# A change to a kernel

A Trainium2 kernel in raw Bass. Each change is traced through the code before it is run; then its result is given, and at the end why.

## The inputs

From the reference program:

~~~python
kernel_name = 'mk_cond_resid_d2_seqx_r8_5a7c06'
~~~

The reference program's inputs, by name, type and shape:

~~~text
x: float32 [16, 128, 128]
cond_8: float32 [16, 8]
L0_cond_W_base: float32 [128, 128]
L0_cond_b_base: float32 [128]
L0_cond_As: float32 [8, 16, 128]
L0_cond_Bs: float32 [8, 128, 16]
L1_cond_skill_gate: float32 [8, 128, 512]
L1_cond_skill_up: float32 [8, 128, 512]
L1_cond_skill_down: float32 [8, 512, 128]
L1_cond_shared_gate: float32 [128, 512]
L1_cond_shared_up: float32 [128, 512]
L1_cond_shared_down: float32 [512, 128]
~~~

## The kernel

This version passes the check below. Lines that stand in the diff are not repeated here, as marked.

~~~python
from contextlib import ExitStack
import concourse.bass as bass
from concourse import mybir
F32 = mybir.dt.float32
F32R = mybir.dt.float32r
U32 = mybir.dt.uint32
I32 = mybir.dt.int32
ALU = mybir.AluOpType
ACT = mybir.ActivationFunctionType
LORA_SCALING = 2.0
GRAD_SCALE = 1.0 / 12.0
def lora_then_top2_moe(nc, x, cond, W_base, b_base, As, Bs, ex_gate, ex_up, ex_down,
                       sh_gate, sh_up, sh_down, out):
    B, S, H = x.shape
    E, _, I = ex_gate.shape
    R = As.shape[1]
    P = 128
    assert S == P and H == P and E * R == P and I == 512
    GB = I // S
    NG = B // GB
    NC = I // P
    SLOTS = 4
    RAW = 3 * I
    SPLIT = 2 * RAW
    G_HI, G_LO, U_HI, U_LO, DOWN = 0, I, 2 * I, 3 * I, 4 * I
    with ExitStack() as ctx:
        def sb(name, shape, dt=F32):
            return ctx.enter_context(nc.sbuf_tensor(name, shape, dt))
        def sem(name):
            return ctx.enter_context(nc.semaphore(name))
        cond_sb = sb("cond_sb", [B, E])
        a_sb = sb("a_sb", [P, H])
        b_nat = sb("b_nat", [H, E, R])
        w_nat = sb("w_nat", [H, H])
        bias = sb("bias", [H, 1])
        ident = sb("ident", [P, P])
        ones = sb("ones", [B, P])
        bT = sb("bT", [P, H])
        wT = sb("wT", [H, H])
        cond_er = sb("cond_er", [B, E, R])
        lora_s = sb("lora_s", [P, B])
        top8 = sb("top8", [B, 8])
        top_idx = sb("top_idx", [B, 8], U32)
        top_idxf = sb("top_idxf", [B, 2])
        rt = sb("rt", [B, 32])
        rdiag = sb("rdiag", [B, 4, B])
        wgt = sb("wgt", [P, 2, B])
        eidx = sb("eidx", [1, 2 * B], I32)
        xn = sb("xn", [P, B, H])
        xT = sb("xT", [P, B, S])
        sB = sb("sB", [P, 2, GB, H])
        work = sb("work", [P, 4, I])
        x1s = sb("x1s", [P, B, 2, S], F32R)
        s1T = sb("s1T", [P, I])
        raw_sh = sb("raw_sh", [P, RAW])
        raw_ex = sb("raw_ex", [P, SLOTS, RAW])
        wsh = sb("wsh", [P, SPLIT], F32R)
        wex = sb("wex", [P, E * SPLIT], F32R)
        hT_hi = sb("hT_hi", [P, 2, I], F32R)
        hT_lo = sb("hT_lo", [P, 2, I], F32R)
        xst = sb("xst", [P, 2, 2, S], F32R)
        def f32(ap):
            return ap.bitcast(F32)
        bank = [ctx.enter_context(nc.psum_tensor(f"bank{i}", [P, I], F32)) for i in range(8)]
        gate_ps = [bank[0], bank[2]]
        up_ps = [bank[1], bank[3]]
# ... lines 67 to 78 stand in the diff
        sB_ready = sem("sB_ready")
        xT_ps = sem("xT_ps")
        xT_ready = sem("xT_ready")
        delta_ps = sem("delta_ps")
        weff_ready = sem("weff_ready")
        x1_ps = sem("x1_ps")
        x1_ready = sem("x1_ready")
        x1hi_ready = sem("x1hi_ready")
# ... lines 87 to 92 stand in the diff
        ex_lo = sem("ex_lo")
        ex_dhi = sem("ex_dhi")
        ex_dlo = sem("ex_dlo")
        gate_done = sem("gate_done")
        up_done = sem("up_done")
        gelu_done = sem("gelu_done")
        h_done = sem("h_done")
        hT_done = sem("hT_done")
        hi_done = sem("hi_done")
        lo_done = sem("lo_done")
        down_done = sem("down_done")
        sum_done = sem("sum_done")
        sumT_done = sem("sumT_done")
        base_done = sem("base_done")
        xst_ready = sem("xst_ready")
        acc_done = sem("acc_done")
        out_ready = sem("out_ready")
        st_out = sem("st_out")
        gelu_sb = [work[:, 0, :], work[:, 1, :]]
        h_sb = [work[:, 2, :], work[:, 3, :]]
        base = xT
        def x1_hi(g):
            return x1s[:, bass.ds(g * GB, GB), 0, :]
        def x1_lo(g):
            return x1s[:, bass.ds(g * GB, GB), 1, :]
        NU = NG * NC
        NE = 2 * B
        block = ctx.enter_context(nc.Block())
        @block.sync
        def _(sp):
# ... lines 123 to 135 stand in the diff
                if e >= SLOTS:
                    sp.wait_ge(ex_lo, 2 * (e - SLOTS) + 2)
                    sp.wait_ge(ex_dlo, e - SLOTS + 1)
                slot = raw_ex[:, e % SLOTS, :]
                sp.dma_start(slot[:, 0:I], ex_gate[e]).then_inc(ld_ex[e % 2], 16)
                sp.dma_start(slot[:, I:2 * I], ex_up[e]).then_inc(ld_ex[e % 2], 16)
                sp.dma_start(slot[:, 2 * I:RAW].rearrange("p (c h) -> p c h", c=NC),
                             ex_down[e].rearrange("(c p) h -> p c h", p=P)).then_inc(ld_ex[e % 2], 16)
            with sp.Fori(0, B) as b:
                sp.wait_ge(out_ready, b + 1)
                sp.dma_start(out[bass.ds(b, 1)].rearrange("b s h -> s (b h)"),
                             base[:, bass.ds(b, 1), :].rearrange("p b h -> p (b h)")).then_inc(st_out, 16)
            sp.wait_ge(st_out, 16 * B)
        @block.gpsimd
        def _(pool):
            pool.memset(ident[:, :], 0.0).then_inc(ident_zero, 1)
            pool.memset(ones[:, :], 1.0).then_inc(consts, 1)
# ... lines 153 to 173 stand in the diff
                split_down(raw_ex[:, e % SLOTS, :], wex[:, e * SPLIT + DOWN:(e + 1) * SPLIT],
# ... lines 175 to 181 stand in the diff
            with pool.Fori(1, B // 2) as i:
                for j in range(2):
                    pool.wait_ge(up_done, 4 * i + (NU + 2 * j - 2))
                    stage(2 * i + j, j)
        @block.scalar
        def _(act):
            act.dma_start(b_nat[:, :, :], Bs.rearrange("e o r -> o e r")).then_inc(ld_b, 16)
            act.dma_start(a_sb[:, :], As.rearrange("e r c -> (e r) c")).then_inc(ld_a, 16)
            act.dma_start(bias[:, :], b_base.rearrange("(o a) -> o a", a=1)).then_inc(ld_bias, 16)
# ... lines 191 to 206 stand in the diff
                    act.wait_ge(h_done, t - 1)
                act.activation(gelu_sb[q], gate_ps[q][:, :], ACT.Gelu_apprx_tanh).then_inc(gelu_done, 1)
            def hi_shared(t, q):
                act.wait_ge(h_done, t + 1)
                if not (isinstance(t, int) and t < 2):
                    act.wait_ge(down_done, t - 1)
                act.copy(hT_hi[:, q, :], h_sb[q]).then_inc(hi_done, 1)
            def hi_expert(t, q):
                act.wait_ge(hT_done, t - (NU - 1))
                act.wait_ge(down_done, t - 1)
                act.copy(hT_hi[:, q, :], bank[6 + q][:, :]).then_inc(hi_done, 1)
            def split_hi(g, c):
                half = c % 2
                e = 2 * g + c // 2
                act.wait_ge(ld_ex[c // 2], 48 * g + 48)
                act.copy(wex[:, bass.ds(e * SPLIT + 2 * half * I, I)],
                         raw_ex[:, bass.ds(e % SLOTS, 1), half * I:(half + 1) * I].rearrange("p a n -> p (a n)")
                         ).then_inc(ex_hi, 1)
            def base_copy(g):
                act.wait_ge(sumT_done, g + 1)
                act.copy(base[:, bass.ds(g * GB, GB), :],
                         bank[5][:, :].rearrange("p (b s) -> p b s", b=GB)).then_inc(base_done, 1)
            def shared_group(g):
                for c in range(NC):
                    t = NC * g + c
                    gelu(t, c % 2)
# ... lines 233 to 238 stand in the diff
            with act.Fori(1, NG) as g:
                shared_group(g)
            for n in range(4):
                gelu(NU + n, n % 2)
                if n == 0:
# ... lines 244 to 255 stand in the diff
            dve.wait_ge(ld_cond, 16)
            dve.tensor_scalar(cond_er[:, :, :], cond_sb[:, :].rearrange("b (e a) -> b e a", a=1).to_broadcast([B, E, R]),
                              LORA_SCALING, None, ALU.mult).then_inc(cond_er_ready, 1)
            dve.max(top8[:, :], cond_sb[:, :]).then_inc(rt_step, 1)
# ... lines 260 to 321 stand in the diff
                if not (isinstance(t, int) and t < 2):
                    dve.wait_ge(lo_done, t - 1)
                dve.tensor_tensor(h_sb[q], up_ps[q][:, :], gelu_sb[q], ALU.mult).then_inc(h_done, 1)
            def h_expert(t, q, b, k):
                dve.wait_ge(up_done, t + 1)
                dve.wait_ge(gelu_done, t + 1)
                if isinstance(t, int) and t < NU + 2:
                    dve.wait_ge(lo_done, t - 1)
                dve.scalar_tensor_tensor(h_sb[q], up_ps[q][:, :], wgt[:, k, bass.ds(b, 1)], gelu_sb[q],
                                         ALU.mult, ALU.mult).then_inc(h_done, 1)
            def lo(t, q, src):
                dve.wait_ge(hi_done, t + 1)
                if not (isinstance(t, int) and t < 2):
                    dve.wait_ge(down_done, t - 1)
                dve.tensor_tensor(hT_lo[:, q, :], src, f32(hT_hi[:, q, :]), ALU.subtract).then_inc(lo_done, 1)
            def split_lo(g, c):
                half = c % 2
                e = 2 * g + c // 2
                dve.wait_ge(ex_hi, NC * g + (c + 1))
                dve.tensor_tensor(wex[:, bass.ds(e * SPLIT + (2 * half + 1) * I, I)],
                                  raw_ex[:, bass.ds(e % SLOTS, 1), half * I:(half + 1) * I].rearrange("p a n -> p (a n)"),
                                  f32(wex[:, bass.ds(e * SPLIT + 2 * half * I, I)]),
                                  ALU.subtract).then_inc(ex_lo, 1)
            def sum_group(g):
                dve.wait_ge(down_done, NC * g + NC)
                if not (isinstance(g, int) and g == 0):
                    dve.wait_ge(sumT_done, g)
                dve.tensor_tensor(s1T[:, :].rearrange("p (b s) -> p b s", b=GB),
                                  bank[4][:, :].rearrange("p (b s) -> p b s", b=GB),
                                  xn[:, bass.ds(g * GB, GB), :], ALU.add).then_inc(sum_done, 1)
            def shared_group(g):
                for c in range(NC):
                    t = NC * g + c
                    h_shared(t, c % 2)
                    if not (isinstance(t, int) and t == 0):
                        lo(t - 1, (c + 1) % 2, h_sb[(c + 1) % 2])
# ... lines 358 to 363 stand in the diff
                dve.tensor_tensor(of_b, bank[4 + j][:, 0:H], of_b, ALU.add).then_inc(acc_done, 1)
                dve.wait_ge(acc_done, b + 1)
                dve.tensor_tensor(of_b, bank[4 + j][:, H:2 * H], of_b, ALU.add).then_inc(out_ready, 1)
            shared_group(0)
            with dve.Fori(1, NG) as g:
                shared_group(g)
            dve.wait_ge(setup_sb, 5)
            for n in range(4):
                h_expert(NU + n, n % 2, n // 2, n % 2)
                if n == 0:
                    lo(NU - 1, 1, h_sb[1])
                else:
                    lo(NU + n - 1, (n + 1) % 2, bank[6 + (n + 1) % 2][:, :])
                if n == 1:
                    sum_group(NG - 1)
                if n == 3:
# ... lines 380 to 388 stand in the diff
                        result(2 * i, 0)
            lo(NU + NE - 1, 1, bank[7][:, :])
            result(B - 1, 1)
        @block.tensor
# ... lines 393 to 432 stand in the diff
                for first, ps, done in ((G_HI, gate_ps[q], gate_done), (U_HI, up_ps[q], up_done)):
                    w_hi = wsh[:, first + c * P:first + (c + 1) * P]
                    w_lo = wsh[:, first + I + c * P:first + I + (c + 1) * P]
                    pe.matmul(ps[:, :], w_hi, x1_hi(g), start=True, stop=False)
                    pe.matmul(ps[:, :], w_hi, x1_lo(g), start=False, stop=False)
                    pe.matmul(ps[:, :], w_lo, x1_hi(g), start=False, stop=True).then_inc(done, 1)
# ... lines 439 to 446 stand in the diff
                pe.matmul(bank[4][:, :], w_hi, hT_lo[:, q, :], start=False, stop=False)
                pe.matmul(bank[4][:, :], w_lo, hT_hi[:, q, :], start=False, stop=(c == NC - 1)
                          ).then_inc(down_done, 1)
            def sum_transposes(g):
                pe.wait_ge(sum_done, g + 1)
                if not (isinstance(g, int) and g == 0):
                    pe.wait_ge(base_done, g)
                for j in range(GB):
                    mm = pe.transpose(bank[5][:, j * H:(j + 1) * H], s1T[:, j * S:(j + 1) * S], ident[:, :])
                mm.then_inc(sumT_done, 1)
            def shared_group(g):
                first = isinstance(g, int) and g == 0
                for c in range(NC):
                    gate_up_shared(g, c)
                    if c >= 2:
                        down_shared(g, c - 2)
                    elif not first:
# ... lines 464 to 511 stand in the diff
                    down_shared(NG - 1, NC - 1)
# ... lines 513 to 527 stand in the diff
_OUTS = [((16, 128, 128), "float32")]
def kernel(**inputs):
    import numpy as _np
    import concourse.bacc as _bacc
    from concourse import mybir as _mybir
    from concourse.bass_utils import run_bass_kernel_spmd as _run
    nc = _bacc.Bacc("TRN2", target_bir_lowering=False, num_devices=1)
    arrays, args = {}, []
    for name in _INS:
        a = _np.ascontiguousarray(inputs[name])
        arrays[f"in_{name}_dram"] = a
        args.append(nc.dram_tensor(f"in_{name}_dram", a.shape, _mybir.dt.from_np(a.dtype), kind="ExternalInput").ap())
    for i, (shape, dtype) in enumerate(_OUTS):
        dt = _mybir.dt.from_np(_np.dtype(dtype))
        args.append(nc.dram_tensor(f"out_{i}_dram", shape, dt, kind="ExternalOutput").ap())
    lora_then_top2_moe(nc, *args)
    r = _run(nc, [arrays], core_ids=[0])
    return r.results[0]["out_0_dram"]
~~~

## The check

Each version is built for the chip and then run in the instruction-level simulator with its race detector on. The run must end, and the outputs must be finite and agree with the reference within bounds. A version can fail by a data race, a semaphore race, a deadlock, NaN or inf, wrong values, a read of memory that it has not written, or a refusal by the build. The simulator fills memory that was never written with NaN and refuses most reads of bytes that still belong to an earlier tile.

## Change 1, to the kernel above

~~~diff
--- before.py
+++ after.py
@@ -67,12 +67,15 @@
         ld_small = [sem(f"ld_{n}") for n in ("cond", "a", "b", "w", "bias")]
         ld_cond, ld_a, ld_b, ld_w, ld_bias = ld_small
         ld_x = [sem(f"ld_x{g}") for g in range(NG)]
-        ld_sh = sem("ld_sh")
+        ld_sh_gate = sem("ld_sh_gate")
+        ld_sh_up = sem("ld_sh_up")
+        ld_sh_down = sem("ld_sh_down")
         ld_ex = [sem("ld_ex_even"), sem("ld_ex_odd")]
         consts = sem("consts")
         ident_zero = sem("ident_zero")
         rt_step = sem("rt_step")
         exp_done = sem("exp_done")
+        gelu_table = sem("gelu_table")
         cond_er_ready = sem("cond_er_ready")
         setup_ps = sem("setup_ps")
         setup_sb = sem("setup_sb")
@@ -87,6 +90,7 @@
         x1lo_ready = sem("x1lo_ready")
         sh_hi = sem("sh_hi")
         sh_lo = sem("sh_lo")
+        sh_glo = sem("sh_glo")
         sh_dhi = sem("sh_dhi")
         sh_dlo = sem("sh_dlo")
         ex_hi = sem("ex_hi")
@@ -123,13 +127,16 @@
             sp.dma_start(cond_sb[:, :], cond).then_inc(ld_cond, 16)
             sp.dma_start(xn[:, 0:GB, :], x[0:GB].rearrange("b s h -> s b h")).then_inc(ld_x[0], 16)
             sp.dma_start(w_nat[:, :], W_base).then_inc(ld_w, 16)
-            for g in range(1, NG):
+            def load_x(g):
                 sp.dma_start(xn[:, g * GB:(g + 1) * GB, :],
                              x[g * GB:(g + 1) * GB].rearrange("b s h -> s b h")).then_inc(ld_x[g], 16)
-            sp.dma_start(raw_sh[:, 0:I], sh_gate).then_inc(ld_sh, 16)
-            sp.dma_start(raw_sh[:, I:2 * I], sh_up).then_inc(ld_sh, 16)
+            load_x(1)
+            sp.dma_start(raw_sh[:, 0:I], sh_gate).then_inc(ld_sh_gate, 16)
+            load_x(2)
+            sp.dma_start(raw_sh[:, I:2 * I], sh_up).then_inc(ld_sh_up, 16)
+            load_x(3)
             sp.dma_start(raw_sh[:, 2 * I:RAW].rearrange("p (c h) -> p c h", c=NC),
-                         sh_down.rearrange("(c p) h -> p c h", p=P)).then_inc(ld_sh, 16)
+                         sh_down.rearrange("(c p) h -> p c h", p=P)).then_inc(ld_sh_down, 16)
             for e in range(E):
                 if e >= 2:
                     sp.wait_ge(ld_ex[e % 2], 48 * (e // 2))
@@ -153,21 +160,15 @@
             pool.wait_ge(ident_zero, 1)
             pool.affine_select(out=ident[:, :], in_=ident[:, :], compare_op=ALU.not_equal, fill=1.0,
                                base=0, pattern=[[-1, P]], channel_multiplier=1).then_inc(consts, 1)
-            pool.wait_ge(setup_sb, 2)
-            for g in range(NG):
-                if g >= 2:
-                    pool.wait_ge(delta_ps, g - 1)
-                for j in range(GB):
-                    b = g * GB + j
-                    pool.tensor_scalar(sB[:, g % 2, j, :], bT[:, :], lora_s[:, b:b + 1], None,
-                                       ALU.mult).then_inc(sB_ready, 1)
             def split_down(raw, dst, hi_sem, lo_sem, n):
                 src = raw[:, 2 * I:RAW].rearrange("p (c h) -> p c h", c=NC)
                 d = dst.rearrange("p (c v h) -> p c v h", c=NC, v=2)
                 pool.tensor_copy(d[:, :, 0, :], src).then_inc(hi_sem, 1)
                 pool.wait_ge(hi_sem, n)
                 pool.tensor_tensor(d[:, :, 1, :], src, f32(d[:, :, 0, :]), ALU.subtract).then_inc(lo_sem, 1)
-            pool.wait_ge(ld_sh, 48)
+            pool.wait_ge(sh_hi, 1)
+            pool.tensor_tensor(wsh[:, I:2 * I], raw_sh[:, 0:I], f32(wsh[:, 0:I]), ALU.subtract).then_inc(sh_glo, 1)
+            pool.wait_ge(ld_sh_down, 16)
             split_down(raw_sh[:, :], wsh[:, DOWN:SPLIT], sh_dhi, sh_dlo, 1)
             for e in range(E):
                 pool.wait_ge(ld_ex[e % 2], 48 * (e // 2 + 1))
@@ -175,7 +176,7 @@
                            ex_dhi, ex_dlo, e + 1)
             def stage(b, j):
                 pool.tensor_copy(xst[:, j, :, :], f32(x1s[:, bass.ds(b, 1), :, :]).rearrange("p a v s -> p (a v) s")
-                                 ).then_inc(xst_ready, 1)
+                                 ).then_inc(xst_ready, 2)
             pool.wait_ge(x1lo_ready, NG)
             for j in range(2):
                 stage(j, j)
@@ -191,16 +192,25 @@
             act.wait_ge(rt_step, 3)
             act.activation(rt[:, 8:16], top8[:, :], ACT.Exp, bias=rt[:, 0:1],
                            accum_out=rt[:, 1:2]).then_inc(exp_done, 1)
-            for g in range(NG):
+            act.wait_ge(exp_done, 1)
+            act.activation(rt[:, 24:25], rt[:, 8:9], ACT.Gelu_apprx_tanh).then_inc(gelu_table, 1)
+            def copy_xT(g):
                 act.wait_ge(xT_ps, g + 1)
-                act.copy(xT[:, g * GB:(g + 1) * GB, :], bank[g][:, :].rearrange("p (b s) -> p b s", b=GB)
+                act.copy(xT[:, g * GB:(g + 1) * GB, :], bank[4 + g][:, :].rearrange("p (b s) -> p b s", b=GB)
                          ).then_inc(xT_ready, 1)
-            for g in range(NG):
-                if g < 2:
-                    act.wait_ge(ld_sh, 48)
-                    act.copy(wsh[:, 2 * g * I:(2 * g + 1) * I], raw_sh[:, g * I:(g + 1) * I]).then_inc(sh_hi, 1)
+            def split_x1_hi(g):
                 act.wait_ge(x1_ready, g + 1)
                 act.copy(x1_hi(g), xn[:, g * GB:(g + 1) * GB, :]).then_inc(x1hi_ready, 1)
+            copy_xT(0)
+            copy_xT(1)
+            act.wait_ge(ld_sh_gate, 16)
+            act.copy(wsh[:, 0:I], raw_sh[:, 0:I]).then_inc(sh_hi, 1)
+            copy_xT(2)
+            split_x1_hi(0)
+            act.wait_ge(ld_sh_up, 16)
+            act.copy(wsh[:, 2 * I:3 * I], raw_sh[:, I:2 * I]).then_inc(sh_hi, 1)
+            copy_xT(3)
+            split_x1_hi(1)
             def gelu(t, q):
                 act.wait_ge(gate_done, t + 1)
                 if not (isinstance(t, int) and t < 2):
@@ -233,6 +243,8 @@
                     if not (isinstance(t, int) and t == 0):
                         hi_shared(t - 1, (c + 1) % 2)
                     split_hi(g, c)
+                    if c < 2 and isinstance(g, int) and g == 0:
+                        split_x1_hi(2 + c)
                     if c == 3 and not (isinstance(g, int) and g == 0):
                         base_copy(g - 1)
             shared_group(0)
@@ -244,12 +256,12 @@
                     hi_shared(NU - 1, 1)
                 else:
                     hi_expert(NU + n - 1, (n + 1) % 2)
-                if n == 3:
+                if n == 2:
                     base_copy(NG - 1)
-            with act.Fori(1, B // 2) as i:
+            with act.Fori(4, NE - 3, 4) as n0:
                 for n in range(4):
-                    gelu(4 * i + (NU + n), n % 2)
-                    hi_expert(4 * i + (NU + n - 1), (n + 1) % 2)
+                    gelu(n0 + (NU + n), n % 2)
+                    hi_expert(n0 + (NU + n - 1), (n + 1) % 2)
             hi_expert(NU + NE - 1, 1)
         @block.vector
         def _(dve):
@@ -260,62 +272,87 @@
             dve.wait_ge(rt_step, 1)
             dve.max_index(top_idx[:, :], top8[:, :], cond_sb[:, :]).then_inc(rt_step, 1)
             dve.tensor_scalar(rt[:, 0:1], top8[:, 0:1], -1.0, None, ALU.mult).then_inc(rt_step, 1)
-            dve.wait_ge(exp_done, 1)
-            dve.reciprocal(rt[:, 2:3], rt[:, 1:2]).then_inc(rt_step, 1)
-            dve.wait_ge(rt_step, 4)
-            dve.tensor_scalar(rt[:, 16:18], rt[:, 8:10], rt[:, 2:3], None, ALU.mult).then_inc(rt_step, 1)
-            dve.wait_ge(rt_step, 5)
-            dve.tensor_tensor(rt[:, 3:4], rt[:, 16:17], rt[:, 17:18], ALU.add).then_inc(rt_step, 1)
-            dve.wait_ge(rt_step, 6)
-            dve.reciprocal(rt[:, 4:5], rt[:, 3:4]).then_inc(rt_step, 1)
-            dve.wait_ge(rt_step, 7)
-            dve.tensor_scalar(rt[:, 18:20], rt[:, 16:18], rt[:, 4:5], None, ALU.mult).then_inc(rt_step, 1)
-            dve.wait_ge(rt_step, 8)
-            dve.tensor_scalar(rt[:, 20:22], rt[:, 18:20], GRAD_SCALE, None, ALU.mult).then_inc(rt_step, 1)
-            dve.wait_ge(rt_step, 9)
-            dve.scalar_tensor_tensor(rt[:, 22:24], rt[:, 18:20], 1.0 - GRAD_SCALE, rt[:, 20:22],
-                                     ALU.mult, ALU.add).then_inc(rt_step, 1)
-            dve.tensor_copy(top_idxf[:, :], top_idx[:, 0:2]).then_inc(rt_step, 1)
-            dve.wait_ge(consts, 2)
-            dve.wait_ge(rt_step, 11)
-            for k in range(2):
-                dve.tensor_scalar(rdiag[:, k, :], ident[0:B, 0:B], rt[:, 22 + k:23 + k], None,
-                                  ALU.mult).then_inc(rt_step, 1)
-            for k in range(2):
-                dve.tensor_scalar(rdiag[:, 2 + k, :], ident[0:B, 0:B], top_idxf[:, k:k + 1], None,
-                                  ALU.mult).then_inc(rt_step, 1)
-            dve.wait_ge(setup_ps, 1)
-            dve.tensor_copy(lora_s[:, :], bank[6][:, 0:B]).then_inc(setup_sb, 1)
-            dve.wait_ge(setup_ps, 2)
-            dve.tensor_copy(bT[:, :], bank[4][:, 0:H]).then_inc(setup_sb, 1)
-            dve.wait_ge(setup_ps, 3)
-            dve.tensor_copy(wT[:, :], bank[5][:, 0:H]).then_inc(setup_sb, 1)
-            dve.wait_ge(setup_sb, 3)
-            for g in range(NG):
+            def rest_of_router():
+                dve.wait_ge(exp_done, 1)
+                dve.reciprocal(rt[:, 2:3], rt[:, 1:2]).then_inc(rt_step, 1)
+                dve.wait_ge(rt_step, 4)
+                dve.tensor_scalar(rt[:, 16:18], rt[:, 8:10], rt[:, 2:3], None, ALU.mult).then_inc(rt_step, 1)
+                dve.wait_ge(rt_step, 5)
+                dve.tensor_tensor(rt[:, 3:4], rt[:, 16:17], rt[:, 17:18], ALU.add).then_inc(rt_step, 1)
+                dve.wait_ge(rt_step, 6)
+                dve.reciprocal(rt[:, 4:5], rt[:, 3:4]).then_inc(rt_step, 1)
+                dve.wait_ge(rt_step, 7)
+                dve.tensor_scalar(rt[:, 18:20], rt[:, 16:18], rt[:, 4:5], None, ALU.mult).then_inc(rt_step, 1)
+                dve.wait_ge(rt_step, 8)
+                dve.tensor_scalar(rt[:, 20:22], rt[:, 18:20], GRAD_SCALE, None, ALU.mult).then_inc(rt_step, 1)
+                dve.wait_ge(rt_step, 9)
+                dve.scalar_tensor_tensor(rt[:, 22:24], rt[:, 18:20], 1.0 - GRAD_SCALE, rt[:, 20:22],
+                                         ALU.mult, ALU.add).then_inc(rt_step, 1)
+                dve.tensor_copy(top_idxf[:, :], top_idx[:, 0:2]).then_inc(rt_step, 1)
+                dve.wait_ge(consts, 2)
+                dve.wait_ge(rt_step, 11)
+                for k in range(2):
+                    dve.tensor_scalar(rdiag[:, k, :], ident[0:B, 0:B], rt[:, 22 + k:23 + k], None,
+                                      ALU.mult).then_inc(rt_step, 1)
+                for k in range(2):
+                    dve.tensor_scalar(rdiag[:, 2 + k, :], ident[0:B, 0:B], top_idxf[:, k:k + 1], float(SPLIT),
+                                      ALU.mult, ALU.mult).then_inc(rt_step, 1)
+            def scale_B(g):
+                if g >= 2:
+                    dve.wait_ge(delta_ps, g - 1)
+                dve.tensor_tensor(sB[:, g % 2, :, :],
+                                  bT[:, :].rearrange("p (a o) -> p a o", a=1).to_broadcast([P, GB, H]),
+                                  lora_s[:, g * GB:(g + 1) * GB].rearrange("p (b a) -> p b a", a=1)
+                                  .to_broadcast([P, GB, H]), ALU.mult).then_inc(sB_ready, 1)
+            def w_eff(g):
                 dve.wait_ge(delta_ps, g + 1)
                 dve.tensor_tensor(work[:, g, :].rearrange("p (b o) -> p b o", b=GB),
-                                  bank[4 + g][:, :].rearrange("p (b o) -> p b o", b=GB),
+                                  bank[g][:, :].rearrange("p (b o) -> p b o", b=GB),
                                   wT[:, :].rearrange("p (a o) -> p a o", a=1).to_broadcast([P, GB, H]),
                                   ALU.add).then_inc(weff_ready, 1)
-            dve.wait_ge(ld_bias, 16)
-            for g in range(NG):
+            def first_layer(g):
                 dve.wait_ge(x1_ps, g + 1)
                 dve.wait_ge(xT_ready, g + 1)
                 dve.scalar_tensor_tensor(xn[:, g * GB:(g + 1) * GB, :],
-                                         bank[g][:, :].rearrange("p (b s) -> p b s", b=GB), bias[:, 0:1],
+                                         bank[4 + g][:, :].rearrange("p (b s) -> p b s", b=GB), bias[:, 0:1],
                                          xT[:, g * GB:(g + 1) * GB, :], ALU.add, ALU.add).then_inc(x1_ready, 1)
-                if g < 2:
-                    dve.wait_ge(sh_hi, g + 1)
-                    dve.tensor_tensor(wsh[:, (2 * g + 1) * I:(2 * g + 2) * I], raw_sh[:, g * I:(g + 1) * I],
-                                      f32(wsh[:, 2 * g * I:(2 * g + 1) * I]), ALU.subtract).then_inc(sh_lo, 1)
+            def split_x1_lo(g):
                 dve.wait_ge(x1hi_ready, g + 1)
                 dve.tensor_tensor(x1_lo(g), xn[:, g * GB:(g + 1) * GB, :], f32(x1_hi(g)),
                                   ALU.subtract).then_inc(x1lo_ready, 1)
-            dve.wait_ge(setup_ps, 4)
-            dve.tensor_copy(wgt[:, :, :], bank[7][:, 0:2 * B].rearrange("p (k b) -> p k b", k=2)
-                            ).then_inc(setup_sb, 1)
-            dve.tensor_copy(eidx[:, :].rearrange("p (b k) -> p k b", k=2),
-                            bank[7][0:1, 2 * B:4 * B].rearrange("p (k b) -> p k b", k=2)).then_inc(setup_sb, 1)
+            dve.wait_ge(setup_ps, 1)
+            dve.tensor_copy(lora_s[:, :], bank[5][:, 0:B]).then_inc(setup_sb, 1)
+            dve.wait_ge(setup_ps, 2)
+            dve.tensor_copy(bT[:, :], bank[7][:, 0:H]).then_inc(setup_sb, 1)
+            dve.wait_ge(setup_sb, 2)
+            scale_B(0)
+            scale_B(1)
+            dve.wait_ge(setup_ps, 3)
+            dve.tensor_copy(wT[:, :], bank[6][:, 0:H]).then_inc(setup_sb, 1)
+            dve.wait_ge(setup_sb, 3)
+            w_eff(0)
+            scale_B(2)
+            w_eff(1)
+            scale_B(3)
+            dve.wait_ge(ld_bias, 16)
+            first_layer(0)
+            w_eff(2)
+            split_x1_lo(0)
+            first_layer(1)
+            w_eff(3)
+            dve.wait_ge(sh_hi, 2)
+            dve.tensor_tensor(wsh[:, 3 * I:4 * I], raw_sh[:, I:2 * I], f32(wsh[:, 2 * I:3 * I]),
+                              ALU.subtract).then_inc(sh_lo, 1)
+            first_layer(2)
+            split_x1_lo(1)
+            first_layer(3)
+            rest_of_router()
+            def router_result():
+                dve.wait_ge(setup_ps, 4)
+                dve.tensor_copy(wgt[:, :, :], bank[5][:, 0:2 * B].rearrange("p (k b) -> p k b", k=2)
+                                ).then_inc(setup_sb, 1)
+                dve.tensor_copy(eidx[:, :].rearrange("p (b k) -> p k b", k=2),
+                                bank[5][0:1, 2 * B:4 * B].rearrange("p (k b) -> p k b", k=2)).then_inc(setup_sb, 1)
             def h_shared(t, q):
                 dve.wait_ge(up_done, t + 1)
                 dve.wait_ge(gelu_done, t + 1)
@@ -358,6 +395,10 @@
                     if c == 1 and not (isinstance(g, int) and g == 0):
                         sum_group(g - 1)
                     split_lo(g, c)
+                    if c < 2 and isinstance(g, int) and g == 0:
+                        split_x1_lo(2 + c)
+                    if c == 3 and isinstance(g, int) and g == 0:
+                        router_result()
             def result(b, j):
                 of_b = base[:, bass.ds(b, 1), :].rearrange("p a h -> p (a h)")
                 dve.wait_ge(down_done, 2 * b + (NU + 2))
@@ -380,9 +421,10 @@
                     dve.wait_ge(base_done, NG)
                     result(0, 0)
             with dve.Fori(1, B // 2) as i:
+                n0 = dve.snap(4 * i)
                 for n in range(4):
-                    h_expert(4 * i + (NU + n), n % 2, 2 * i + n // 2, n % 2)
-                    lo(4 * i + (NU + n - 1), (n + 1) % 2, bank[6 + (n + 1) % 2][:, :])
+                    h_expert(n0 + (NU + n), n % 2, 2 * i + n // 2, n % 2)
+                    lo(n0 + (NU + n - 1), (n + 1) % 2, bank[6 + (n + 1) % 2][:, :])
                     if n == 1:
                         result(2 * i - 1, 1)
                     if n == 3:
@@ -393,40 +435,49 @@
         def _(pe):
             pe.wait_ge(consts, 2)
             pe.wait_ge(cond_er_ready, 1)
-            pe.transpose(bank[6][:, 0:B], cond_er[:, :, :].rearrange("b e r -> b (e r)"), ident[0:B, 0:B]
+            pe.transpose(bank[5][:, 0:B], cond_er[:, :, :].rearrange("b e r -> b (e r)"), ident[0:B, 0:B]
                          ).then_inc(setup_ps, 1)
             pe.wait_ge(ld_b, 16)
-            pe.transpose(bank[4][:, 0:H], b_nat[:, :, :].rearrange("o e r -> o (e r)"), ident[:, :]
+            pe.transpose(bank[7][:, 0:H], b_nat[:, :, :].rearrange("o e r -> o (e r)"), ident[:, :]
                          ).then_inc(setup_ps, 1)
-            pe.wait_ge(ld_w, 16)
-            pe.transpose(bank[5][:, 0:H], w_nat[:, :], ident[:, :]).then_inc(setup_ps, 1)
-            for g in range(NG):
+            def x_transposes(g):
                 pe.wait_ge(ld_x[g], 16)
                 for j in range(GB):
-                    mm = pe.transpose(bank[g][:, j * S:(j + 1) * S], xn[:, g * GB + j, :], ident[:, :])
+                    mm = pe.transpose(bank[4 + g][:, j * S:(j + 1) * S], xn[:, g * GB + j, :], ident[:, :])
                 mm.then_inc(xT_ps, 1)
-            pe.wait_ge(ld_a, 16)
-            pe.wait_ge(setup_sb, 3)
-            for g in range(NG):
-                pe.wait_ge(sB_ready, GB * (g + 1))
-                pe.matmul(bank[4 + g][:, :], a_sb[:, :], sB[:, g % 2, :, :].rearrange("p b o -> p (b o)"),
+            def delta_w(g):
+                pe.wait_ge(sB_ready, g + 1)
+                pe.matmul(bank[g][:, :], a_sb[:, :], sB[:, g % 2, :, :].rearrange("p b o -> p (b o)"),
                           start=True, stop=True).then_inc(delta_ps, 1)
-            for g in range(NG):
+            def first_layer(g):
                 pe.wait_ge(weff_ready, g + 1)
                 pe.wait_ge(xT_ready, g + 1)
                 for j in range(GB):
-                    mm = pe.matmul(bank[g][:, j * S:(j + 1) * S], work[:, g, j * H:(j + 1) * H],
+                    mm = pe.matmul(bank[4 + g][:, j * S:(j + 1) * S], work[:, g, j * H:(j + 1) * H],
                                    xT[:, g * GB + j, :], start=True, stop=True)
                 mm.then_inc(x1_ps, 1)
-            pe.wait_ge(rt_step, 15)
-            pe.matmul(bank[7][:, 0:4 * B], ones[:, :], rdiag[:, :, :].rearrange("p k b -> p (k b)"),
-                      start=True, stop=True).then_inc(setup_ps, 1)
+            x_transposes(0)
+            pe.wait_ge(ld_w, 16)
+            pe.transpose(bank[6][:, 0:H], w_nat[:, :], ident[:, :]).then_inc(setup_ps, 1)
+            pe.wait_ge(ld_a, 16)
+            delta_w(0)
+            pe.wait_ge(setup_sb, 3)
+            x_transposes(1)
+            delta_w(1)
+            first_layer(0)
+            x_transposes(2)
+            delta_w(2)
+            first_layer(1)
+            x_transposes(3)
+            delta_w(3)
+            first_layer(2)
+            first_layer(3)
             def gate_up_shared(g, c):
                 q = c % 2
                 t = NC * g + c
                 if isinstance(t, int) and t < 2:
-                    pe.wait_ge(x1_ready, 2 * t + 2)
-                else:
+                    pe.wait_ge(weff_ready, 2 * t + 2)
+                elif isinstance(t, int) and t < 4:
                     pe.wait_ge(h_done, t - 1)
                 if c == 0:
                     pe.wait_ge(x1lo_ready, g + 1)
@@ -439,8 +490,12 @@
             def down_shared(g, c):
                 q = c % 2
                 pe.wait_ge(lo_done, NC * g + (c + 1))
-                if c == 0 and not (isinstance(g, int) and g == 0):
-                    pe.wait_ge(sum_done, g)
+                if c == 0:
+                    if isinstance(g, int) and g == 0:
+                        pe.wait_ge(x1_ready, 1)
+                        pe.wait_ge(sh_dlo, 1)
+                    else:
+                        pe.wait_ge(sum_done, g)
                 w_hi = wsh[:, DOWN + 2 * c * H:DOWN + (2 * c + 1) * H]
                 w_lo = wsh[:, DOWN + (2 * c + 1) * H:DOWN + (2 * c + 2) * H]
                 pe.matmul(bank[4][:, :], w_hi, hT_hi[:, q, :], start=(c == 0), stop=False)
@@ -464,48 +519,48 @@
                         down_shared(g - 1, c + 2)
                     if c == 2 and not first:
                         sum_transposes(g - 1)
-            def gate_up_expert(n, q, j, batches):
-                w0 = pe.value_load(eidx[0:1, bass.ds(n, 1)], min_val=0, max_val=E - 1) * SPLIT
-                pe.wait_ge(h_done, n + (NU - 1))
-                if q == 0:
-                    pe.wait_ge(xst_ready, batches)
+                    if c == 2 and first:
+                        pe.wait_ge(rt_step, 15)
+                        pe.wait_ge(x1_ready, 2)
+                        pe.matmul(bank[5][:, 0:4 * B], ones[:, :], rdiag[:, :, :].rearrange("p k b -> p (k b)"),
+                                  start=True, stop=True).then_inc(setup_ps, 1)
+            def weights_of(n):
+                return pe.value_load(eidx[0:1, bass.ds(n, 1)], min_val=0, max_val=(E - 1) * SPLIT)
+            def gate_up_expert(q, j, w0):
                 for first, ps, done in ((G_HI, gate_ps[q], gate_done), (U_HI, up_ps[q], up_done)):
-                    pe.matmul(ps[:, :], xst[:, j, 0, :], wex[:, bass.ds(w0 + first, I)], start=True, stop=False)
-                    pe.matmul(ps[:, :], xst[:, j, 0, :], wex[:, bass.ds(w0 + (first + I), I)], start=False, stop=False)
-                    pe.matmul(ps[:, :], xst[:, j, 1, :], wex[:, bass.ds(w0 + first, I)], start=False, stop=True
-                              ).then_inc(done, 1)
+                    w_hi = wex[:, bass.ds(w0 + first, I)]
+                    w_lo = wex[:, bass.ds(w0 + (first + I), I)]
+                    pe.matmul(ps[:, :], xst[:, j, 0, :], w_hi, start=True, stop=False)
+                    pe.matmul(ps[:, :], xst[:, j, 1, :], w_hi, start=False, stop=False)
+                    pe.matmul(ps[:, :], xst[:, j, 0, :], w_lo, start=False, stop=True).then_inc(done, 1)
             def h_transposes(n, q):
                 pe.wait_ge(h_done, n + (NU + 1))
-                if not (isinstance(n, int) and n < 2):
-                    pe.wait_ge(lo_done, n + (NU - 1))
                 for c in range(NC):
                     mm = pe.transpose(bank[6 + q][:, c * P:(c + 1) * P], h_sb[q][:, c * P:(c + 1) * P], ident[:, :])
                 mm.then_inc(hT_done, 1)
-            def down_expert(n, q, k, j):
-                y = bank[4 + j]
-                w0 = pe.value_load(eidx[0:1, bass.ds(n, 1)], min_val=0, max_val=E - 1) * SPLIT
+            def down_expert(n, q, k, j, w0):
                 pe.wait_ge(lo_done, n + (NU + 1))
-                if k == 0 and j == 1:
-                    pe.wait_ge(base_done, NG)
                 for c in range(NC):
-                    at = DOWN + 2 * c * H
-                    hT = hT_hi[:, q, c * P:(c + 1) * P]
-                    pe.matmul(y[:, 0:2 * H], hT, wex[:, bass.ds(w0 + at, 2 * H)],
-                              start=(k == 0 and c == 0), stop=False, skip_group_check=True)
-                    mm = pe.matmul(y[:, 0:H], hT_lo[:, q, c * P:(c + 1) * P], wex[:, bass.ds(w0 + at, H)],
-                                   start=False, stop=(k == 1 and c == NC - 1), skip_group_check=True)
+                    w = wex[:, bass.ds(w0 + (DOWN + 2 * c * H), 2 * H)]
+                    pe.matmul(bank[4 + j][:, 0:2 * H], hT_hi[:, q, c * P:(c + 1) * P], w,
+                              start=(k == 0 and c == 0), stop=False)
+                    mm = pe.matmul(bank[4 + j][:, 0:2 * H], hT_lo[:, q, c * P:(c + 1) * P], w,
+                                   start=False, stop=(k == 1 and c == NC - 1))
                 mm.then_inc(down_done, 1)
-            pe.wait_ge(sh_lo, 2)
-            pe.wait_ge(sh_dlo, 1)
+            pe.wait_ge(sh_glo, 1)
+            pe.wait_ge(sh_lo, 1)
             shared_group(0)
             with pe.Fori(1, NG) as g:
                 shared_group(g)
             down_shared(NG - 1, NC - 2)
+            pe.wait_ge(setup_sb, 5)
+            w_at = [weights_of(n) for n in range(4)]
             pe.wait_ge(ex_lo, 2 * E)
             pe.wait_ge(ex_dlo, E)
-            pe.wait_ge(setup_sb, 5)
             for n in range(4):
-                gate_up_expert(n, n % 2, n // 2, n // 2 + 1)
+                if n % 2 == 0:
+                    pe.wait_ge(xst_ready, n + 2)
+                gate_up_expert(n % 2, n // 2, w_at[n])
                 if n >= 1:
                     h_transposes(n - 1, (n + 1) % 2)
                 if n == 1:
@@ -513,15 +568,23 @@
                 if n == 2:
                     sum_transposes(NG - 1)
                 if n >= 2:
-                    down_expert(n - 2, n % 2, n % 2, 0)
-            with pe.Fori(1, B // 2) as i:
+                    down_expert(n - 2, n % 2, n % 2, 0, w_at[n - 2])
+            pe.wait_ge(base_done, NG)
+            with pe.Fori(4, NE - 3, 4) as n0:
+                w_at = {}
                 for n in range(4):
-                    gate_up_expert(4 * i + n, n % 2, n // 2, 2 * i + (n // 2 + 1))
-                    h_transposes(4 * i + (n - 1), (n + 1) % 2)
-                    down_expert(4 * i + (n - 2), n % 2, n % 2, (n // 2 + 1) % 2)
+                    w_at[n] = weights_of(n0 + n)
+                    if n % 2 == 0:
+                        pe.wait_ge(xst_ready, n0 + (n + 2))
+                    gate_up_expert(n % 2, n // 2, w_at[n])
+                    if n < 2:
+                        w_at[n - 2] = weights_of(n0 + (n - 2))
+                    h_transposes(n0 + (n - 1), (n + 1) % 2)
+                    down_expert(n0 + (n - 2), n % 2, n % 2, (n // 2 + 1) % 2, w_at[n - 2])
+            w_at = [weights_of(NE - 2), weights_of(NE - 1)]
             h_transposes(NE - 1, 1)
-            down_expert(NE - 2, 0, 0, 1)
-            down_expert(NE - 1, 1, 1, 1)
+            down_expert(NE - 2, 0, 0, 1, w_at[0])
+            down_expert(NE - 1, 1, 1, 1, w_at[1])
 _INS = ["x", "cond_8", "L0_cond_W_base", "L0_cond_b_base", "L0_cond_As", "L0_cond_Bs",
         "L1_cond_skill_gate", "L1_cond_skill_up", "L1_cond_skill_down",
         "L1_cond_shared_gate", "L1_cond_shared_up", "L1_cond_shared_down"]
~~~

### Trace

Step 1. Hunks in order.
- Semaphores: `ld_sh` becomes three; `gelu_table` and `sh_glo` are new.
- SP: x loads interleave with the shared weight loads.
- Pool: the sB scaling goes; the gate lo split enters (`sh_glo`); `stage` increments `xst_ready` by 2.
- ACT: a Gelu into rt[:,24:25]; `copy_xT` from bank 4+g; x1 hi splits 2 and 3 move into shared group 0; `base_copy(NG-1)` moves to n==2; the Fori counts slots.
- DVE: setup reordered, scale_B moved here, index diagonal times SPLIT, router late, `router_result` in group 0.
- PE: setup banks permuted, several `h_done`/`lo_done`/`base_done` waits dropped, offsets preloaded, down lo matmul widened to 2H.

Sizes: S=H=128, I=512, B=16, E=8, GB=4, NG=4, NC=4, NU=16, NE=32, SPLIT=3072.

Step 2. Setup banks. The lora transpose uses bank 5, B uses 7, x group 0 uses 4, W uses 6. `x_transposes(1)` overwrites bank 5 after `pe.wait_ge(setup_sb, 3)`, which follows the DVE copies out of 5, 7 and 6. Groups 2 and 3 come later still. `first_layer(g)` on PE overwrites bank 4+g after `xT_ready` g+1, so ACT has read it. Deltas land in banks 0..3, untouched before.

Step 3. Can setup deadlock? PE `delta_w(0)` needs sB_ready 1; DVE gives it after setup_ps 2, already issued. DVE then needs setup_ps 3, issued before delta_w(0). w_eff(0) needs delta_ps 1, scale_B(2) delta_ps 1, w_eff(1) delta_ps 2. PE first_layer(0) needs weff 1. DVE first_layer(0) needs x1_ps 1; w_eff(2) needs delta_ps 3, which PE issues right after first_layer(0). split_x1_lo(0) needs ACT past copy_xT(2), i.e. xT_ps 3, also issued then. `sh_hi` 2 follows split_x1_hi(0) and a load. first_layer(2) needs weff 3; split_x1_lo(1) needs ACT past xT_ps 4. PE delta_w(3) needs sB_ready 4, issued before DVE first_layer(0). Every wait points backwards.

Step 4. sB has two slots: `dve.wait_ge(delta_ps, g - 1)` at g=2 is 1 and at g=3 is 2, so the old reader is done. One increment per group matches the wait g+1. lora_s and bT are covered by setup_sb 2 and wT by 3. The broadcast operands are SBUF reads with step 0 in free dims, partitions in dim 0.

Step 5. Shared weights. Pool reads raw gate and wsh[0:I] after sh_hi 1, which ACT raises after `ld_sh_gate` 16. DVE's up split waits sh_hi 2. PE waits sh_glo 1 and sh_lo 1, and `sh_dlo` before the first down. Each reader has a writer before it.

Step 6. Does `gate_up_shared` lose its guard for t>=4? It overwrites the banks of t-2, read by gelu(t-2) and h(t-2). Before gate_up(t), PE has run the down of slot t-3, which waited for lo(t-3). DVE runs `h_shared(t)` then `lo(t-1)`, so lo(t-3) stands behind h(t-2). At t=4, down(0,1) waited lo_done 2; lo(1) stands behind h(2). At t=5, down(0,2) waited lo_done 3, behind h(3). At t=15, lo(12) stands behind h(13). The Trainium skill's VectorE page says the next op does not start until the pipe empties, and h waited `gelu_done`. For t=0,1 `weff_ready` 2 and 4 free banks 0..3; t=2,3 keep h_done.

Step 7. Expert gate_up drops h_done too. Slot 0 needs h(14) and slot 1 needs h(15). down_shared(3,2) waited lo_done 15, so lo(14), behind h(15): both covered. Slot n>=2 follows h_transposes(n-2), which waited h_done n+NU-1. Loop trip n0=4, n=0: h_transposes(2) ran in the unrolled n=3. Closed.

Step 8. h_transposes drops lo_done. Writing bank 6+q at n needs hi and lo of slot n-2 finished. It waits for h(NU+n); DVE runs lo(NU+n-2) one iteration earlier, and lo waited hi_done. n=0,1 find banks 6 and 7 read by first_layer long before.

Step 9. xst counts. Stages 0,1 give 2,4; waits n+2 at n=0,2 are 2,4. In the loop n0=4 waits 6,8; n0=28 waits 30,32, and sixteen stages total 32. Pool's overwrite guard up_done 4i+NU+2j-2 still names the last user. Is an increment of 2 legal on a compute instruction? The overview states compute semaphores step by 1, beside the DMA 16. The Trainium skill does not say how a larger step is refused; `then_inc` takes the amount as an argument. A residual risk, not a finding.

Step 10. Offsets. rdiag holds idx*3072, at most 21504, exact in fp32; one-hot sums through `ones` stay exact. max_val is 21504; the furthest slice ends 21504+3072=24576, the width of wex. `weights_of` follows setup_sb 5. `Fori(4, NE - 3, 4)` gives 4..28, seven trips as before, with eidx index at most 31. w_at[-2], w_at[-1] are loaded at n=0,1 before use.

Step 11. Down. Both matmuls now cover y[:,0:2H]; result adds both halves, and the extra lo*lo term only refines. Bank 5 at slot 2 follows `pe.wait_ge(base_done, NG)`. Bank 4 at slot 0 follows sum_done 4; at slot 4 it waits lo(NU+4), behind result(0,0) on DVE. Bank 5 at slot 6 waits lo(NU+6), in DVE n=3, behind result(1,1).

Step 12. base_copy(3) at ACT n==2 needs sumT_done 4. PE issues it in n==2 after h_transposes(1); sum_group(3) runs in DVE n==1 after the last shared down. No later ACT work is required, so no cycle.

Step 13. Router matmul into bank 5 at PE c==2: rt_step 15 comes from DVE before group 0, and x1_ready 2 frees bank 5. DVE reads it at c==3 after setup_ps 4. sum_transposes(0) rewrites bank 5 after sum_done 1, later on DVE. rt_step still counts 3+8+4=15. Bank 4's first down waits x1_ready 1.

Step 14. Moved x1 splits: ACT c=0,1 makes x1hi 3,4; DVE consumes them after split_lo of the same c, both in the same order. PE groups 2 and 3 wait x1lo_ready 3 and 4, Pool waits 4. Column rt[:,24] meets no other user, and rt[:,8] is waited through exp_done.

Step 15. Weighing: no access was left unordered and no wait unreachable. The riskiest new access is gate_up_shared over banks still read by h(t-2); `pe.wait_ge(lo_done, NC * g + (c + 1))` closes it through DVE order. What stays open is the step of 2 and any register limit at build. The forecast is a pass.

Verdict before the run: it passes the check (chance of passing: 84 in 100).

### Result

The version passed the check.

## Why change 1 passed

A near version failed with a data race:

~~~text
RaceCondition: Single-core race (core 0)
READ(wsh) without proper synchronization with prior op WRITE(wsh) which is Pool instruction #10, but this READ is only synchronized with Pool instructions through #9.
Prior Instruction I-132 :  PL TensorCopy wait:S[ld_sh_down]>=16 out=[dt.float32r@wsh_set+2048:[[3072, 128], [256, 4], [1, 128]]] in=[dt.float32@raw_sh_set+1024:[[1536, 128], [1, 512]]]  update:S[sh_dhi]++1
[cut]
~~~

From that version to this one:

~~~diff
--- before.py
+++ after.py
@@ -494,4 +494,5 @@
                     if isinstance(g, int) and g == 0:
                         pe.wait_ge(x1_ready, 1)
+                        pe.wait_ge(sh_dlo, 1)
                     else:
                         pe.wait_ge(sum_done, g)
~~~

The change removes `pe.wait_ge(sh_dlo, 1)` from in front of `shared_group(0)` and puts it in `down_shared`, inside `if c == 0:` for the int group 0. The waits left at the front, `sh_glo` 1 and `sh_lo` 1, cover only the gate and up weights (the hi halves through `sh_hi`), and Pool now runs the gate subtract before `split_down`. So nothing at the front orders PE after the split of `sh_down`.

The near version lacks exactly the moved line. Its message names a Pool TensorCopy that waits `ld_sh_down` 16, writes from wsh+2048 (DOWN = 4 × 512) and increments `sh_dhi`: the hi half from `split_down`. The read is ordered only through Pool #9, likely the `sh_glo` subtract. The reader is not named; it is likely the first `w_hi` matmul into `bank[4]`.

With the line in place, `sh_dlo` 1 comes from the lo subtract, which itself waits `sh_dhi` 1, so one wait covers both halves. PE is in order there, so later downs inherit it; in the earlier kernel the front wait did this. The rule, from the message: a read on one engine of what another engine wrote must be reached by a wait that covers the write's completion. Other new orderings also close, such as `gate_up_shared` from slot 4 through `lo_done`.

The trace in hindsight. The forecast was right. Step 5 decided it, with "`sh_dlo` before the first down"; it did not spell out that `sh_dlo` also covers the hi copy through `sh_dhi`. Step 6 leaned on the VectorE page's pipe-empty sentence without its qualification that an op that is not held starts earlier; the simulator pass does not settle that for the chip. Step 15 ranked the gate and up banks as riskiest, while the near version broke at the down weights. The result settles, for this builder and simulator, the doubts left open in steps 9 and 15: the `xst_ready` step of 2 and the register limit.

To carry over. When a start-up wait is split and moved to a later first use, check that every weight region still has its own wait before its first reader, and that the semaphore waited on also covers the earlier writes of that region.
